# A change to a kernel

A Trainium2 kernel in raw Bass. Each change is traced through the code before it is run; then its result is given, and at the end why.

## The inputs

From the reference program:

~~~python
kernel_name = 'mk_audio_tower_d1_tok_audfeat768_r4_6ced37'
~~~

The reference program's inputs, by name, type and shape:

~~~text
x: float32 [64, 256, 128]
L0_tok_W: float32 [192, 2048]
L0_tok_b: float32 [192]
L0_tok_gamma: float32 [192]
L0_tok_beta: float32 [192]
L0_attn_ln_w: float32 [192]
L0_attn_ln_b: float32 [192]
L0_attn_W_in: float32 [192, 902]
L0_attn_conv_w: float32 [512, 4]
L0_attn_conv_b: float32 [512]
L0_attn_dt_bias: float32 [6]
L0_attn_A_log: float32 [6]
L0_attn_D: float32 [6]
L0_attn_rms_w: float32 [384]
L0_attn_W_out: float32 [384, 192]
L0_ffn_Wg: float32 [3, 192]
L0_ffn_W1: float32 [3, 192, 768]
L0_ffn_b1: float32 [3, 768]
L0_ffn_W2: float32 [3, 768, 192]
L0_ffn_b2: float32 [3, 192]
~~~

## The kernel

This version passes the check below. Parts that the changes do not touch are left out, as marked.

~~~python
from contextlib import ExitStack
import concourse.bass as bass
from concourse import mybir
F32 = mybir.dt.float32
F32R = mybir.dt.float32r
I32 = mybir.dt.int32
U32 = mybir.dt.uint32
ALU = mybir.AluOpType
ACT = mybir.ActivationFunctionType
AX = mybir.AxisListType
ds = bass.ds
EPS = 1e-5
LOG_MAX = 88.6
RATE_UNIT = 2.0 ** 64
DECAY_MAX = 1024.0
LOG1P_TERMS = [1 / 17, 1 / 15, 1 / 13, 1 / 11, 1 / 9, 1 / 7, 1 / 5, 1 / 3]
def need(eng, s, n):
    if isinstance(n, int) and n <= 0:
        return
    eng.wait_ge(s, n)
class Steps:
    def __init__(self, eng, s, per, index):
        self.eng, self.s, self.per, self.base, self.n = eng, s, per, index * per, 0
    def did(self, ins):
        self.n += 1
        assert self.n <= self.per
        ins.then_inc(self.s, 1)
    def settle(self):
        self.eng.wait_ge(self.s, self.base + self.n)
    def then(self, ins):
        self.did(ins)
        self.settle()
def audio_tower(nc, x, tok_W, tok_b, tok_gamma, tok_beta, ln_w, ln_b, W_in, conv_w, conv_b, dt_bias,
                A_log, D, rms_w, W_out, Wg, W1, b1, W2, b2, out):
    NSEQ, S, F = x.shape
    DM, KP = tok_W.shape
    PL = KP // F
    ST = PL // 2
    NP = (S - PL) // ST + 1
    BLK = S // ST
    SB = 128 // BLK
    T = SB * NP
    NG = NSEQ // (2 * SB)
    T2 = 2 * T
    DH = DM // 2
    DI = W_out.shape[0]
    NC = DI // 128
    H = D.shape[0]
    HD = DI // H
    NS = (conv_w.shape[0] - DI) // 2
    WI = W_in.shape[1]
    TAPS = conv_w.shape[1]
    NE, _, FF = W1.shape
    FC = FF // 128
    FH = FF // 2
    NTOK = NSEQ * NP
    NT = NSEQ // SB + NE - 1
    SLOTS = NT * SB
    ROW = DM + 2
    MISS = 4096
    CH = NC + 1
# ... lines 62 to 67 left out
    with ctx:
        def sb(name, shape, dt=F32, stack=ctx):
            return stack.enter_context(nc.sbuf_tensor(name, shape, dt))
        def sem(name):
            return ctx.enter_context(nc.semaphore(name))
        bank = [ctx.enter_context(nc.psum_tensor(f"bank{i}", [128, 512], F32)) for i in range(8)]
# ... lines 74 to 101 left out
        WT = sb("WT", [128, PL, 2 * DM], F32R)
        WIh = sb("WIh", [DH, 2, WI], F32R)
        WIl = sb("WIl", [DH, 2, WI], F32R)
        W1h = sb("W1h", [DH + 1, NE * 2 * FF], F32R)
        W1l = sb("W1l", [DH + 1, NE * 2 * FF], F32R)
        W2s = sb("W2s", [128, NE * FC, 2 * DM], F32R)
# ... lines 108 to 114 stand in the diff
        k4 = sb("k4", [NSEQ, NSEQ // SB])
# ... lines 116 to 121 stand in the diff
        xTl = sb("xTl", [128, 2, ST * 128], F32R, one)
        raw = ExitStack()
        wtraw = sb("wtraw", [DH, 2, KP], stack=raw)
        wiraw = sb("wiraw", [DH, 2, WI], stack=raw)
# ... lines 126 to 140 left out
        taps = sb("taps", [128, CH, T2], stack=one)
# ... lines 142 to 144 left out
        BC = sb("BC", [128, T2], stack=one)
# ... lines 146 to 163 left out
        st2 = sb("st2", [T, 2, 6], stack=one)
        mv2 = sb("mv2", [T, 2, 2], stack=one)
# ... lines 166 to 171 stand in the diff
        bTh = sb("bTh", [DH + 1, 2, 2 * T], F32R)
        bTl = sb("bTl", [DH + 1, 2, 2 * T], F32R)
        hg = sb("hg", [T, 2, FF])
# ... lines 175 to 195 stand in the diff
        bE = bank[2]
        bX = bank[3]
        bP = (bank[4], bank[5])
# ... lines 199 to 209 stand in the diff
        p_mask = sem("p_mask")
        p_idle = sem("p_idle")
# ... lines 212 to 215 left out
        t_wt = sem("t_wt")
        a_wt = sem("a_wt")
        v_wt = sem("v_wt")
        v_alog = sem("v_alog")
        v_wo = sem("v_wo")
        t_x = sem("t_x")
        a_xh = sem("a_xh")
# ... lines 223 to 230 stand in the diff
        t_dt = sem("t_dt")
        v_dtv = sem("v_dtv")
# ... lines 233 to 250 left out
        t_mean = sem("t_mean")
        v_mean = sem("v_mean")
# ... lines 253 to 273 left out
        EMB, EMB_READ, EMB_STAT = 4, 2, 4
        VLN, VLN_H0, VLN_STAT, VLN_XC, VLN_AN = 5, 1, 3, 4, 5
        LNP, LNP_RS0, LNP_H0, LNP_RS1, LNP_SKIP = 8, 2, 4, 7, 8
# ... lines 277 to 283 stand in the diff
        eD = (bank[5], bank[6])
        HT = FC // 2 * T
        R_SCORE, R_PICK, R_PLACE = 1, 2, 3
        VR_LOGIT = 3 + 3
        VR_CHOICE = VR_LOGIT + 4 + 2 * NE
# ... lines 289 to 294 stand in the diff
            eng.wait_ge(v_mean, NG)
        def tiles(eng, at, first):
            for s in range(first, 4):
                at(s, s % 2)
            with eng.Fori(0, (NT - 8) // 2) as m:
# ... lines 300 to 307 left out
        def turns(i, par):
            return (i - par) // 2
        def stage_two_pool(pool):
# ... lines 311 to 317 left out
            def at(s, par):
                if tile(s + 3):
                    i, p = s + 3, (par + 1) % 2
                    need(pool, v_b, left_by(i, 2))
                    gp.tensor_copy(idg[:, p:p + 1], idx[:, ds(i, 1)]).then_inc(p_id, 1)
# ... lines 323 to 328 left out
                if tile(s - 2):
                    i, p = s - 2, par
                    need(pool, c_s[p], 16 * turns(i, p))
                    gp.tensor_copy(ids[:, p:p + 1], idx[:, ds(i, 1)]).then_inc(p_is, 1)
# ... lines 333 to 338 left out
                        bounds_check=NTOK - 1, oob_is_err=False).then_inc(c_s[p], 16)
# ... lines 340 to 349 stand in the diff
                    need(act, t_h, left_by(s, 2))
                    ac.activation(hg[:, par, f * FH:(f + 1) * FH], eU[f][0:T, 0:FH], ACT.Gelu)\
                      .then_inc(a_gelu, 1)
                if tile(s + 1):
# ... lines 354 to 356 left out
                    ac.activation(bTh[0:DH, p, :], eB[0:DH, 0:2 * T], ACT.Copy).then_inc(a_b, 1)
# ... lines 358 to 367 left out
                    gelu(1)
# ... lines 369 to 375 stand in the diff
            st.then(ve.tensor_reduce(tcol[:, 0:1], tpos[:, :], AX.X, ALU.add))
            st.did(ve.tensor_scalar(tcol[:, 1:2], tcol[:, 0:1], float(MISS), None, ALU.add))
            dve.wait_ge(t_r, R_SCORE)
            st.then(ve.tensor_copy(lgt[:, 0, :], bank[3][0:NSEQ, 0:NE]))
            st.then(ve.tensor_reduce(sm[:, 0:1], lgt[:, 0, :], AX.X, ALU.max))
            st.then(ve.tensor_scalar(sm[:, 1:2], sm[:, 0:1], -1.0, None, ALU.mult))
# ... lines 382 to 413 left out
            spread = seq_of[:, :].unsqueeze(1).broadcast_to((T, NT, SB))
            st.did(ve.tensor_tensor(pick[:, :, :], bank[4][0:T, 0:SLOTS].rearrange("p (k q) -> p k q", q=SB),
                                    spread, ALU.mult))
            st.then(ve.tensor_tensor(pickw[:, :, :], bank[5][0:T, 0:SLOTS].rearrange("p (k q) -> p k q", q=SB),
                                     spread, ALU.mult))
            st.then(ve.tensor_reduce(idf[:, :], pick[:, :, :], AX.X, ALU.add))
# ... lines 420 to 425 stand in the diff
                dve.wait_ge(t_dn, i + 1)
                need(dve, c_s[p], 16 * turns(i, p))
                st.then(ve.tensor_tensor(res[:, p, :], eD[p][0:T, DM:2 * DM], b2c[:, ds(e * DM, DM)], ALU.add))
                st.then(ve.tensor_tensor(res[:, p, :], eD[p][0:T, 0:DM], res[:, p, :], ALU.add))
                st.did(ve.scalar_tensor_tensor(res[:, p:p + 1, :], res[:, p:p + 1, :], wt[:, ds(i, 1)],
                                               resid[:, ds(i, 1), :], ALU.mult, ALU.add))
            def at(s, par):
# ... lines 433 to 438 left out
                if tile(s + 2):
                    i, p = s + 2, par
                    dve.wait_ge(c_g[p], 16 * (turns(i, p) + 1))
# ... lines 442 to 454 left out
                          .then_inc(v_hl, 1)
# ... lines 456 to 462 stand in the diff
            last.then_inc(t_r, 1)
            pe.wait_ge(v_r, VR_CHOICE)
            te.matmul(bank[3][0:NSEQ, 8:8 + NE], tri[:, :], oh[:, 1, :], start=True, stop=True)
            te.matmul(bank[3][0:NSEQ, 16:16 + NE], ones[0:NSEQ, 0:NSEQ], oh[:, 1, :], start=True, stop=True)\
# ... lines 467 to 469 left out
            te.matmul(bank[5][0:T, 0:SLOTS], wcol[:, :], slot[:, :], start=True, stop=True).then_inc(t_r, 1)
            pe.wait_ge(v_r, VR_ALL)
            pe.wait_ge(p_clear, 3)
            pe.wait_ge(p_w1, 2 * 2 * NE)
            def at(s, par):
                def up(f, e):
                    need(pe, a_gelu, 2 * (s - 1) + f + 1)
                    n = 0
                    for c in range(2):
                        k = DH + c
                        w = ds(e * (2 * FF) + (c * FF + f * FH), FH)
                        for a, b in ((bTh, W1h), (bTh, W1l), (bTl, W1h)):
                            last = te.matmul(eU[f][0:T, 0:FH], a[0:k, par, c * T:(c + 1) * T], b[0:k, w],
                                             start=(n == 0), stop=(n == 5))
                            n += 1
                    last.then_inc(t_up, 1)
                if tile(s + 1):
# ... lines 487 to 489 left out
                    for c in range(2):
                        last = te.transpose(eB[0:DH, c * T:(c + 1) * T], bb[:, p, c * DH:(c + 1) * DH],
                                            ident[0:T, 0:T])
                    last.then_inc(t_b, 1)
# ... lines 494 to 497 left out
                if tile(s - 2):
# ... lines 499 to 506 left out
                    for c in range(FC):
                        if c > 0:
                            rest(c)
                        last = te.matmul(eD[p][0:T, 0:2 * DM], hTh[:, p, c * T:(c + 1) * T],
# ... lines 511 to 514 left out
                    last.then_inc(t_dn, 1)
                if tile(s - 1):
                    i, p = s - 1, (par + 1) % 2
                    for f in range(2):
                        pe.wait_ge(a_gelu, 2 * i + f + 1)
                        need(pe, v_hl, 2 * (i - 1) + f + 1)
                        for c in range(FC // 2):
                            last = te.transpose(eH[f][:, c * T:(c + 1) * T],
                                                hg[:, p, f * FH + c * 128:f * FH + (c + 1) * 128], ident[0:T, 0:T])
                        last.then_inc(t_h, 1)
# ... lines 525 to 528 left out
        def raw_weights_read(eng):
            eng.wait_ge(t_wt, PL // 2)
            eng.wait_ge(a_wi, 2)
            eng.wait_ge(v_wi, 1)
            eng.wait_ge(v_wo, NC + 1)
        def bodies(eng, body, first, end, last):
            for g in range(first):
                body(g)
            with eng.Fori(first, end) as g:
                body(g)
            for g in range(end, last + 1):
                body(g)
        def at_index(ap, k):
            return ap[k] if isinstance(k, int) else ap[ds(k, 1)].squeeze(0)
        def apart(eng):
            cell = idle[0:1, 0:1] if eng is nc.vector else idle[0:1, 1:2]
# ... lines 545 to 564 stand in the diff
                sp.dma_start(lnb[:, :], ln_b.rearrange("(c p) -> p c", p=DH)).then_inc(c_const, 16)
                sp.dma_start(cw[:, 0, :], conv_w[DI:DI + 128, :]).then_inc(c_const, 16)
                sp.dma_start(cw[:, 1:CH, :], conv_w[0:DI, :].rearrange("(c p) k -> p c k", p=128))\
                  .then_inc(c_const, 16)
                sp.dma_start(cb[:, 0:1], conv_b[DI:DI + 128].rearrange("(p a) -> p a", a=1))\
                  .then_inc(c_const, 16)
                sp.dma_start(cb[:, 1:CH], conv_b[0:DI].rearrange("(c p) -> p c", p=128)).then_inc(c_const, 16)
                sp.dma_start(rmsw[:, :], rms_w.rearrange("(c p) -> p c", p=128)).then_inc(c_const, 16)
                for half in range(2):
                    sp.dma_start(Dc[half * HD:(half + 1) * HD, :],
                                 D.rearrange("(c a) -> a c", a=2)[half, :].partition_broadcast(HD))\
                      .then_inc(c_const, 16)
                for c in range(2):
                    sp.dma_start(WgT[:, c, :], Wg[:, c * DH:(c + 1) * DH].rearrange("e p -> p e"))\
                      .then_inc(c_const, 16)
            w1_t = W1.rearrange("e (c p) f -> (e c) p f", p=DH)
            w2_t = W2.rearrange("e (c p) d -> p (e c) d", p=128)
            def load_experts(i):
                sp.dma_start(w1raw[0:DH, :], at_index(w1_t, i)).then_inc(c_w1, 16)
                sp.dma_start(w1raw[DH:DH + 1, :], b1[ds(i // 2, 1), :]).then_inc(c_w1, 16)
                sp.dma_start(w2raw[:, :, :], w2_t[:, ds(i * NE, NE), :]).then_inc(c_w2, 16)
            load_experts(0)
            hid_t = hid.rearrange("(k b n) r -> k n b r", b=SB, n=NP)
            def body(g):
# ... lines 589 to 591 left out
                if not isinstance(g, int) or g == 2:
                    sp.wait_ge(p_w1, 2 * (g - 1))
                    load_experts(g - 1)
                if live(g - 1):
                    q = g - 1
                    sp.wait_ge(a_si, CH * q + 1)
                    need(sp, t_sd, 4 * (q - 1) + 1)
                    sp.dma_start(CT[:, :], BC[NS:2 * NS, :]).then_inc(c_C, 16)
                if live(g - 3):
                    u = g - 3
                    sp.wait_ge(v_o, OV * u + OV_STAT)
                    sp.wait_ge(p_o, PO * u + PO_R)
# ... lines 604 to 609 stand in the diff
        def _(pool):
# ... lines 611 to 623 left out
            gp.affine_select(out=later[:, :], in_=ones[0:T, 0:NP], compare_op=ALU.is_gt, fill=0.0, base=0,
                             pattern=[[SB, NP]], channel_multiplier=-1).then_inc(p_mask, 1)
            gp.affine_select(out=tri[:, :], in_=ones[0:NSEQ, 0:NSEQ], compare_op=ALU.is_gt, fill=0.0, base=0,
                             pattern=[[1, NSEQ]], channel_multiplier=-1).then_inc(p_mask, 1)
            for dst, pattern, base, by_row in ((k4, [[SB, NSEQ // SB]], 0, 0), (iota_s, [[1, SLOTS]], 0, 0),
                                               (iota_t, [[1, NP]], 0, 0), (rowid, [[0, T]], -MISS, NP)):
# ... lines 630 to 661 stand in the diff
                pool.wait_ge(a_w1, 2 * i + 2)
                gp.tensor_tensor(W1l[:, ds(i * FF, FF)], w1raw[:, :],
                                 W1h[:, ds(i * FF, FF)].bitcast(F32), ALU.subtract).then_inc(p_w1, 1)
                gp.tensor_tensor(W2s[:, ds(i * NE, NE), DM:2 * DM], w2raw[:, :, :],
# ... lines 666 to 677 stand in the diff
                    need(pool, t_y, 2 * u)
                    gp.tensor_tensor(
                        mix[:, 1, :, :].rearrange("p h (n q) -> p h n q", q=SB),
                        score[:, 1, :].rearrange("p (n q) -> p n q", q=SB).unsqueeze(1)
                        .broadcast_to((T, H, NP, SB)),
# ... lines 683 to 689 stand in the diff
                    st.n = PO_RR
                    pool.wait_ge(v_o, OV * u + OV_STAT)
# ... lines 692 to 704 stand in the diff
                    pool.wait_ge(v_sp, SP * q + SP_DT)
                    need(pool, v_mix, 4 * (q - 1) + 3)
                    st.did(gp.tensor_tensor(dteye[:, :, :],
                                            eye[:, :].unsqueeze(1).broadcast_to((T, 2 * H, NP)),
                                            dt[:, :].unsqueeze(2).broadcast_to((T, 2 * H, NP)), ALU.mult))
                    pool.wait_ge(a_dt, 3 * q + 3)
                    need(pool, t_sd, 4 * (q - 1) + 2)
# ... lines 712 to 720 stand in the diff
            ac = nc.scalar
# ... lines 722 to 728 stand in the diff
                    act.wait_ge(t_x, 2 * k + h + 1)
                    need(act, t_emb, k - 1)
                    ac.activation(xTh[:, j, h * 512:(h + 1) * 512], bT[h][:, :], ACT.Copy).then_inc(a_xh, 1)
            def body(g):
# ... lines 733 to 738 left out
                if not isinstance(g, int) or 2 <= g <= 7:
# ... lines 740 to 743 left out
                    ac.activation(W2s[:, ds(i * NE, NE), 0:DM], w2raw[:, :, :], ACT.Copy).then_inc(a_w1, 1)
                if live(g - 1):
                    q = g - 1
                    act.wait_ge(t_xn, q + 1)
                    need(act, v_xn, q)
                    for c in range(2):
                        ac.activation(xnf[:, c, :], bX[0:DH, c * T2:(c + 1) * T2], ACT.Identity,
                                      bias=lnb[:, c:c + 1], scale=lnw[:, c:c + 1]).then_inc(a_xn, 1)
# ... lines 752 to 756 left out
                if live(g - 1):
# ... lines 758 to 762 left out
                    ac.activation(dtw[:, 1, :], dtw[:, 0, :], ACT.Exp, scale=-1.0).then_inc(a_dt, 1)
                    def start(i):
                        act.wait_ge(t_in, NCH * q + i + 1)
                        need(act, v_cv, 3 * CH * (q - 1) + 3 * (i + 1))
                        ac.activation(taps[:, i, :], bP[i % 2][:, 0:T2], ACT.Copy).then_inc(a_cv, 1)
                        need(act, a_si, CH * (q - 1) + i + 1)
                        ac.activation(acc[:, i, :], bP[i % 2][:, 0:T2], ACT.Identity, bias=cb[:, i:i + 1],
                                      scale=cw[:, i, TAPS - 1:TAPS]).then_inc(a_cv, 1)
# ... lines 771 to 797 left out
                if live(g - 1):
# ... lines 799 to 804 left out
                    ac.activation(dec[:, :], dtA[:, :, :].rearrange("p u h -> p (u h)"), ACT.Exp,
                                  scale=-RATE_UNIT).then_inc(a_dt, 1)
# ... lines 807 to 813 left out
            act.wait_ge(c_const, 16 * CONSTS)
# ... lines 815 to 820 left out
        def _(dve):
# ... lines 822 to 828 left out
            ve.tensor_copy(same[:, :].rearrange("p (n q) -> p n q", q=SB),
                           seq_of[:, :].unsqueeze(1).broadcast_to((T, NP, SB))).then_inc(v_mask, 1)
            ve.tensor_scalar(mean_of[:, :], seq_of[:, :], 1.0 / NP, None, ALU.mult).then_inc(v_mask, 1)
            dve.wait_ge(v_mask, 4)
            dve.wait_ge(p_idle, 1)
            dve.wait_ge(p_mask, 8)
# ... lines 835 to 841 stand in the diff
                    dve.wait_ge(a_xh, 2 * k + h + 1)
                    need(dve, t_emb, k - 1)
# ... lines 844 to 880 stand in the diff
                                        ALU.subtract, ALU.mult))
            def mixing_a(u):
                st = Steps(dve, v_mix, 4, u)
# ... lines 884 to 911 left out
            def average(u):
                dve.wait_ge(t_mean, u + 1)
                ve.tensor_copy(means[:, :, ds(2 * SB * u, 2 * SB)],
                               bX[0:DH, 0:4 * SB].rearrange("p (c s) -> p c s", c=2))\
                  .then_inc(v_mean, 1)
# ... lines 917 to 1009 left out
            def normed_rows(u):
                st = Steps(dve, v_o, OV, u)
                st.n = OV_STAT
                dve.wait_ge(p_o, PO * u + PO_R)
                need(dve, t_mean, u)
                for j in range(2):
# ... lines 1016 to 1029 stand in the diff
                    low(2 * g + 1, 1)
# ... lines 1031 to 1037 stand in the diff
                    gating_y(g - 2)
                if live(g - 1):
                    step_sizes(g - 1)
                if live(g - 3):
                    normed_rows(g - 3)
# ... lines 1043 to 1059 stand in the diff
                    for n in range(3 * CH, SP):
# ... lines 1061 to 1069 stand in the diff
              .then_inc(v_wi, 1)
            dve.wait_ge(c_const, 16 * CONSTS)
# ... lines 1072 to 1078 left out
            bodies(dve, body, 4, NG - 1, NG + 2)
            stage_two_dve(dve)
        @block.tensor
# ... lines 1082 to 1096 stand in the diff
                    need(pe, v_xl, 2 * (k - 1) + h + 1)
                    for r in range(4):
                        last = te.transpose(bT[h][:, r * 128:(r + 1) * 128],
# ... lines 1100 to 1105 stand in the diff
                    pe.wait_ge(v_xl, 2 * k + 2)
                    need(pe, v_emb, EMB * (k - 1) + EMB_READ)
                hi = xTh[:, j, :].rearrange("p (r s) -> p r s", s=128)
                lo = xTl[:, j, :].rearrange("p (r s) -> p r s", s=128)
                for t in range(*taps):
                    w = slice(t // ST * SB, t // ST * SB + T)
                    if t > 0:
                        te.matmul(bE[0:T, DM:2 * DM], lo[:, t % ST, w], WT[:, t, 0:DM],
                                  start=False, stop=False, skip_group_check=True)
                    last = te.matmul(bE[0:T, 0:2 * DM], hi[:, t % ST, w], WT[:, t, :],
                                     start=(t == 0), stop=(t == PL - 1), skip_group_check=True)
                    if t == 0:
                        te.matmul(bE[0:T, DM:2 * DM], lo[:, t % ST, w], WT[:, t, 0:DM],
                                  start=False, stop=False, skip_group_check=True)
# ... lines 1120 to 1126 stand in the diff
                    for c in range(2):
                        last = te.transpose(bX[0:DH, c * T2 + j * T:c * T2 + (j + 1) * T],
                                            xc[:, j, c * DH:(c + 1) * DH], ident[0:T, 0:T])
                last.then_inc(t_xn, 1)
            def step_size_inputs(q):
                if isinstance(q, int) and q == 0:
# ... lines 1133 to 1135 left out
                for j in range(2):
                    for c in range(2):
                        last = te.matmul(bX[0:T, 2 * T2 + j * H:2 * T2 + (j + 1) * H],
                                         xnf[:, c, j * T:(j + 1) * T], WDT[:, c, :],
                                         start=(c == 0), stop=(c == 1))
                last.then_inc(t_dt, 1)
            def project(q, chunks):
                pe.wait_ge(v_xn, q + 1)
                cols = [2 * DI] + [DI + 128 * i for i in range(NC)] + [128 * i for i in range(NC)]
                for i in chunks:
# ... lines 1146 to 1155 left out
                    for c in range(2):
                        for w, a in ((WIh, xnh), (WIh, xnl), (WIl, xnh)):
                            last = te.matmul(bIn[i][:, 0:T2], w[:, c, col:col + 128], a[:, c, :],
                                             start=(n == 0), stop=(n == 5))
                            n += 1
                    last.then_inc(t_in, 1)
            def prepare(u):
# ... lines 1163 to 1165 left out
                for j in range(2):
                    last = te.matmul(bX[0:T, j * T:(j + 1) * T], BC[0:NS, j * T:(j + 1) * T],
                                     CT[:, j * T:(j + 1) * T], start=True, stop=True)
                last.then_inc(t_sd, 1)
# ... lines 1170 to 1178 left out
                for j, b in enumerate((bP[1], bY[0])):
                    for c in range(NC):
                        last = te.transpose(b[0:T, c * 128:(c + 1) * 128], xs[:, c, j * T:(j + 1) * T],
                                            ident[:, :])
                    last.then_inc(t_sd, 1)
            def blend(u):
# ... lines 1185 to 1187 left out
                for c in range(NC):
                    y = bY[0][:, c * T2:(c + 1) * T2] if c < 2 else bY[1][:, 0:T2]
                    for j in range(2):
                        for half in range(2):
                            h = 2 * c + half
                            last = te.matmul(y[half * HD:(half + 1) * HD, j * T:(j + 1) * T],
                                             xtok[:, j, h * HD:(h + 1) * HD], mix[:, j, h, :],
                                             start=True, stop=True)
                    if c > 0:
                        last.then_inc(t_y, 1)
            def average(u):
# ... lines 1199 to 1201 left out
                pe.wait_ge(v_dtv, min(u + 3, NG) if isinstance(u, int) else u + 3)
                need(pe, v_mean, u)
                for j in range(2):
                    for c in range(2):
                        col = c * 2 * SB + j * SB
                        last = te.matmul(bX[0:DH, col:col + SB], bn[:, j, c * DH:(c + 1) * DH],
                                         mean_of[:, :], start=True, stop=True)
                last.then_inc(t_mean, 1)
            def emit(u):
# ... lines 1211 to 1217 left out
                for j in range(2):
                    for c in range(NC):
                        last = te.matmul(bP[0][0:T, 2 * DM + j:2 * DM + j + 1], gsq[:, c, j * T:(j + 1) * T],
                                         ones[:, 0:1], start=(c == 0), stop=(c == NC - 1))
                last.then_inc(t_out, 1)
            def body(g):
                if live(g - 2):
                    prepare(g - 2)
                if live(g):
                    embed(2 * g, 0)
# ... lines 1228 to 1230 left out
                    turn_x(2 * g + 2, 0, g + 1)
                if live(g - 2):
# ... lines 1233 to 1251 stand in the diff
                    emit(g - 2)
                if live(g + 1):
# ... lines 1254 to 1279 left out
~~~

## The check

Each version is built for the chip and then run in the instruction-level simulator with its race detector on. The run must end, and the outputs must be finite and agree with the reference within bounds. A version can fail by a data race, a semaphore race, a deadlock, NaN or inf, wrong values, a read of memory that it has not written, or a refusal by the build. The simulator fills memory that was never written with NaN and refuses most reads of bytes that still belong to an earlier tile.

## Change 1, to the kernel above

~~~diff
--- before.py
+++ after.py
@@ -108,7 +108,6 @@
         w1raw = sb("w1raw", [DH + 1, FF])
         w2raw = sb("w2raw", [128, NE, DM])
         WgT = sb("WgT", [DH, 2, NE])
-        b2c = sb("b2c", [T, NE * DM])
         skip = sb("skip", [T, 2 * NG, DM])
         means = sb("means", [DH, 2, NSEQ])
         tri = sb("tri", [NSEQ, NSEQ])
@@ -116,6 +115,21 @@
         iota_s = sb("iota_s", [NSEQ, SLOTS])
         iota_t = sb("iota_t", [T, NP])
         rowid = sb("rowid", [NSEQ, T])
+        lgt = sb("lgt", [NSEQ, 4, NE])
+        sm = sb("sm", [NSEQ, 8])
+        oh = sb("oh", [NSEQ, 6, NE])
+        over = sb("over", [NSEQ, NE, NSEQ // SB])
+        tpos = sb("tpos", [T, NP])
+        tcol = sb("tcol", [T, 2])
+        slot = sb("slot", [NSEQ, SLOTS])
+        wcol = sb("wcol", [NSEQ, T])
+        pick = sb("pick", [T, NT, SB])
+        pickw = sb("pickw", [T, NT, SB])
+        idf = sb("idf", [T, NT])
+        idx = sb("idx", [T, NT], U32)
+        wt = sb("wt", [T, NT])
+        ef = sb("ef", [NSEQ, 2, NT])
+        ei = sb("ei", [NSEQ, NT], I32)
         one = ExitStack()
         xraw = sb("xraw", [128, 2, ST * F], stack=one)
         xTh = sb("xTh", [128, 2, ST * 128], F32R, one)
@@ -166,6 +180,7 @@
         var2 = sb("var2", [T, 2], stack=one)
         bn = sb("bn", [T, 2, DM], stack=one)
         one.close()
+        b2c = sb("b2c", [T, NE * DM])
         rows = sb("rows", [T, 2, ROW])
         resid = sb("resid", [T, NT, DM])
         bb = sb("bb", [T, 2, DM])
@@ -175,21 +190,6 @@
         hTh = sb("hTh", [128, 2, FC * T], F32R)
         hTl = sb("hTl", [128, 2, FC * T], F32R)
         res = sb("res", [T, 2, DM])
-        lgt = sb("lgt", [NSEQ, 4, NE])
-        sm = sb("sm", [NSEQ, 8])
-        oh = sb("oh", [NSEQ, 6, NE])
-        over = sb("over", [NSEQ, NE, NSEQ // SB])
-        tpos = sb("tpos", [T, NP])
-        tcol = sb("tcol", [T, 2])
-        slot = sb("slot", [NSEQ, SLOTS])
-        wcol = sb("wcol", [NSEQ, T])
-        pick = sb("pick", [T, NT, SB])
-        pickw = sb("pickw", [T, NT, SB])
-        idf = sb("idf", [T, NT])
-        idx = sb("idx", [T, NT], U32)
-        wt = sb("wt", [T, NT])
-        ef = sb("ef", [NSEQ, 2, NT])
-        ei = sb("ei", [NSEQ, NT], I32)
         idg = sb("idg", [T, 2], U32)
         ids = sb("ids", [T, 2], U32)
         bT = (bank[0], bank[1])
@@ -199,11 +199,12 @@
         bY = (bank[6], bank[7])
         bIn = (bP[0], bP[1], bP[0], bP[1], bY[0], bY[1], bP[0])
         c_const = sem("c_const")
-        c_wt = sem("c_wt")
+        c_wt = [sem("c_wt0"), sem("c_wt1")]
         c_wi = sem("c_wi")
         c_x = [sem("c_x0"), sem("c_x1")]
         c_C = sem("c_C")
         c_w1 = sem("c_w1")
+        c_b2 = sem("c_b2")
         c_w2 = sem("c_w2")
         c_hid = sem("c_hid")
         p_ident = sem("p_ident")
@@ -223,8 +224,8 @@
         v_xl = sem("v_xl")
         t_emb = sem("t_emb")
         v_emb = sem("v_emb")
-        v_ln = sem("v_ln")
-        p_ln = sem("p_ln")
+        v_ln = [sem("v_ln0"), sem("v_ln1")]
+        p_ln = [sem("p_ln0"), sem("p_ln1")]
         t_xn = sem("t_xn")
         a_xn = sem("a_xn")
         v_xn = sem("v_xn")
@@ -277,7 +278,7 @@
         SP, SP_DT = 17, 15
         OV, OV_MS, OV_ROWS, OV_STAT = 10, 1, 8, 8
         PO, PO_RR, PO_R = 3, 1, 3
-        CONSTS = 18
+        CONSTS = 17
         eB = bank[0]
         eU = (bank[1], bank[2])
         eH = (bank[3], bank[4])
@@ -289,6 +290,9 @@
         VR_PLACE = VR_CHOICE + NE + 7
         VR_TILE = VR_PLACE + NE
         VR_ALL = VR_TILE + 5
+        def averages_done(eng):
+            eng.wait_ge(t_mean, NG)
+            eng.wait_ge(v_mean, NG)
         def stage_one_done(eng):
             eng.wait_ge(c_hid, 32 * NG)
             eng.wait_ge(t_mean, NG)
@@ -340,10 +344,11 @@
             tiles(pool, at, -3)
         def stage_two_act(act):
             ac = nc.scalar
-            stage_one_done(act)
+            averages_done(act)
             act.wait_ge(v_r, VR_LOGIT)
             ac.activation(lgt[:, 1, :], lgt[:, 0, :], ACT.Exp, bias=sm[:, 1:2], accum_out=sm[:, 2:3])\
               .then_inc(a_r, 1)
+            stage_one_done(act)
             def at(s, par):
                 def gelu(f):
                     act.wait_ge(t_up, 2 * s + f + 1)
@@ -369,7 +374,7 @@
             tiles(act, at, -1)
         def stage_two_dve(dve):
             ve = nc.vector
-            stage_one_done(dve)
+            averages_done(dve)
             dve.wait_ge(p_mask, 13)
             st = Steps(dve, v_r, VR_ALL, 0)
             st.then(ve.tensor_tensor(tpos[:, :], iota_t[:, :], eye[:, :], ALU.mult))
@@ -420,6 +425,8 @@
             st.did(ve.tensor_scalar(idx[:, :], idf[:, :], tcol[:, 1:2], None, ALU.add))
             st.then(ve.tensor_reduce(wt[:, :], pickw[:, :, :], AX.X, ALU.add))
             assert st.n == VR_ALL
+            stage_one_done(dve)
+            dve.wait_ge(c_b2, 16)
             def fin(i, p):
                 st = Steps(dve, v_fin, 3, i)
                 e = dve.value_load(ei[0:1, ds(i, 1)], min_val=0, max_val=NE - 1)
@@ -456,7 +463,7 @@
             tiles(dve, at, -2)
         def stage_two_pe(pe):
             te = nc.tensor
-            stage_one_done(pe)
+            averages_done(pe)
             pe.wait_ge(p_mask, 13)
             for c in range(2):
                 last = te.matmul(bank[3][0:NSEQ, 0:NE], means[:, c, :], WgT[:, c, :], start=(c == 0), stop=(c == 1))
@@ -545,20 +552,22 @@
             eng.tensor_tensor(cell, cell, cell, ALU.mult)
         def live(g):
             return not isinstance(g, int) or 0 <= g < NG
+        def is_last(g):
+            return isinstance(g, int) and g == NG - 1
         @block.sync
         def _(sp):
             x_t = x.rearrange("(k b) (m r) f -> k m b (r f)", b=SB, r=ST)
             def load_x(k, j):
                 need(sp, t_x, 2 * (k - 1))
                 sp.dma_start(xraw[:, j, :], at_index(x_t, k)).then_inc(c_x[j], 16)
-            sp.dma_start(wtraw[:, :, :], tok_W.rearrange("(c p) k -> p c k", p=DH)).then_inc(c_wt, 16)
+            for c in range(2):
+                sp.dma_start(wtraw[:, c, :], tok_W[c * DH:(c + 1) * DH, :]).then_inc(c_wt[c], 16)
             load_x(0, 0)
             load_x(1, 1)
             sp.dma_start(wiraw[:, :, :], W_in.rearrange("(c p) k -> p c k", p=DH)).then_inc(c_wi, 16)
             for dst, src in ((tokb, tok_b), (gamma, tok_gamma), (beta, tok_beta), (dtb, dt_bias),
                              (alog, A_log)):
                 sp.dma_start(dst[:, :], src.partition_broadcast(T)).then_inc(c_const, 16)
-            sp.dma_start(b2c[:, :], b2.rearrange("e d -> (e d)").partition_broadcast(T)).then_inc(c_const, 16)
             sp.dma_start(woraw[:, :, :], W_out.rearrange("(c p) d -> p c d", p=128)).then_inc(c_const, 16)
             with nc.allow_non_contiguous_dma(reason="small constants by partition"):
                 sp.dma_start(lnw[:, :], ln_w.rearrange("(c p) -> p c", p=DH)).then_inc(c_const, 16)
@@ -604,6 +613,8 @@
                     for j in range(2):
                         sp.dma_start(at_index(hid_t, 2 * u + j), hrow[:, j, :]).then_inc(c_hid, 16)
             bodies(sp, body, 3, NG - 1, NG + 2)
+            stage_one_done(sp)
+            sp.dma_start(b2c[:, :], b2.rearrange("e d -> (e d)").partition_broadcast(T)).then_inc(c_b2, 16)
             for p in range(2):
                 sp.wait_ge(c_s[p], 16 * (NT // 2))
         @block.gpsimd
@@ -630,32 +641,33 @@
                 gp.iota(dst[:, :], pattern=pattern, base=base, channel_multiplier=by_row,
                         allow_small_or_imprecise_dtypes=True).then_inc(p_mask, 1)
             raw_weights_read(pool)
-            def root_a(k, j):
-                st = Steps(pool, p_ln, LNP, k)
-                pool.wait_ge(v_emb, EMB * k + EMB_STAT)
+            def root_a(q, j):
+                st = Steps(pool, p_ln[j], LNP, q)
+                pool.wait_ge(v_emb, EMB * (2 * q + j) + EMB_STAT)
                 st.then(gp.tensor_tensor(rs0[:, j, 0:1], mv0[:, j, 1:2], eps[0:T, 0:1], ALU.add))
                 st.did(gp.tensor_tensor(rs0[:, j, 1:2], rs0[:, j, 0:1], neg_half[0:T, 0:1], ALU.pow))
                 assert st.n == LNP_RS0
-            def scale(k, j):
-                st = Steps(pool, p_ln, LNP, k)
+            def scale(q, j):
+                st = Steps(pool, p_ln[j], LNP, q)
                 st.n = LNP_RS0
-                pool.wait_ge(v_ln, VLN * k + VLN_H0)
+                pool.wait_ge(v_ln[j], VLN * q + VLN_H0)
                 st.then(gp.tensor_tensor(h0[:, j, :], h0[:, j, :], gamma[:, :], ALU.mult))
                 st.did(gp.tensor_tensor(h0[:, j, :], h0[:, j, :], beta[:, :], ALU.add))
                 assert st.n == LNP_H0
-            def root_b(k, j):
-                st = Steps(pool, p_ln, LNP, k)
+            def root_b(q, j):
+                st = Steps(pool, p_ln[j], LNP, q)
                 st.n = LNP_H0
-                pool.wait_ge(v_ln, VLN * k + VLN_STAT)
+                pool.wait_ge(v_ln[j], VLN * q + VLN_STAT)
                 st.then(gp.tensor_tensor(rs1[:, j, 0:2], mv1[:, j, 1:2].broadcast_to((T, 2)), var_k[0:T, :],
                                          ALU.mult))
                 st.then(gp.tensor_tensor(rs1[:, j, 0:2], rs1[:, j, 0:2], var_c[0:T, :], ALU.add))
                 st.did(gp.tensor_tensor(rs1[:, j, 2:4], rs1[:, j, 0:2], neg_half[0:T, :], ALU.pow))
                 assert st.n == LNP_RS1
-            def add_skip(k, j):
-                st = Steps(pool, p_ln, LNP, k)
+            def add_skip(q, j):
+                k = 2 * q + j
+                st = Steps(pool, p_ln[j], LNP, q)
                 st.n = LNP_RS1
-                pool.wait_ge(v_ln, VLN * k + VLN_AN)
+                pool.wait_ge(v_ln[j], VLN * q + VLN_AN)
                 st.did(gp.tensor_tensor(skip[:, ds(k, 1), :], h0[:, j:j + 1, :], an[:, j:j + 1, :], ALU.add))
                 assert st.n == LNP_SKIP
             def split_experts(i):
@@ -666,12 +678,12 @@
                                  W2s[:, ds(i * NE, NE), 0:DM].bitcast(F32), ALU.subtract).then_inc(p_w1, 1)
             def body(g):
                 if live(g - 1):
-                    scale(2 * (g - 1) + 1, 1)
+                    scale(g - 1, 1)
+                if live(g - 1):
+                    root_b(g - 1, 1)
                 if live(g - 3):
                     pool.wait_ge(v_o, OV * (g - 3) + OV_MS)
                     gp.tensor_tensor(rrms[:, :], msq[:, :], neg_half[0:T, :], ALU.pow).then_inc(p_o, 1)
-                if live(g - 1):
-                    root_b(2 * (g - 1) + 1, 1)
                 if live(g - 2):
                     u = g - 2
                     pool.wait_ge(v_mix, 4 * u + 3)
@@ -683,7 +695,7 @@
                         prod[:, H:2 * H, :].unsqueeze(3).broadcast_to((T, H, NP, SB)),
                         ALU.mult).then_inc(p_mix, 1)
                 if live(g - 1):
-                    add_skip(2 * (g - 1) + 1, 1)
+                    add_skip(g - 1, 1)
                 if live(g - 3):
                     u = g - 3
                     st = Steps(pool, p_o, PO, u)
@@ -692,13 +704,16 @@
                     st.then(gp.tensor_tensor(var2[:, :], mv2[:, :, 1], eps[0:T, :], ALU.add))
                     st.did(gp.tensor_tensor(hrow[:, :, DM + 1], var2[:, :], neg_half[0:T, :], ALU.pow))
                 if live(g):
-                    root_a(2 * g, 0)
-                    scale(2 * g, 0)
-                    root_b(2 * g, 0)
+                    root_a(g, 0)
+                    scale(g, 0)
+                if is_last(g):
+                    root_a(g, 1)
+                if live(g):
+                    root_b(g, 0)
                 if not isinstance(g, int) or 2 <= g <= 7:
                     split_experts(g - 2)
                 if live(g):
-                    add_skip(2 * g, 0)
+                    add_skip(g, 0)
                 if live(g - 1):
                     q = g - 1
                     st = Steps(pool, p_dt, 2, q)
@@ -712,9 +727,9 @@
                     st.did(gp.tensor_tensor(deceye[:, :, :],
                                             eye[:, :].unsqueeze(1).broadcast_to((T, 2 * H, NP)),
                                             dec[:, :].unsqueeze(2).broadcast_to((T, 2 * H, NP)), ALU.mult))
-                if live(g):
-                    root_a(2 * g + 1, 1)
-            bodies(pool, body, 3, NG, NG + 2)
+                if live(g) and not is_last(g):
+                    root_a(g, 1)
+            bodies(pool, body, 3, NG - 1, NG + 2)
             stage_two_pool(pool)
         @block.scalar
         def _(act):
@@ -722,7 +737,7 @@
             for r in range(PL // 2):
                 act.wait_ge(t_wt, r + 1)
                 ac.activation(WT[:, 2 * r:2 * r + 2, 0:DM],
-                              bank[2 + r % 4][:, 0:2 * DM].rearrange("p (t d) -> p t d", t=2),
+                              bank[r][:, 0:2 * DM].rearrange("p (t d) -> p t d", t=2),
                               ACT.Copy).then_inc(a_wt, 1)
             def high(k, j):
                 for h in range(2):
@@ -835,7 +850,7 @@
             for r in range(PL // 2):
                 dve.wait_ge(a_wt, r + 1)
                 ve.tensor_tensor(WT[:, 2 * r:2 * r + 2, DM:2 * DM],
-                                 bank[2 + r % 4][:, 0:2 * DM].rearrange("p (t d) -> p t d", t=2),
+                                 bank[r][:, 0:2 * DM].rearrange("p (t d) -> p t d", t=2),
                                  WT[:, 2 * r:2 * r + 2, 0:DM].bitcast(F32), ALU.subtract).then_inc(v_wt, 1)
             def low(k, j):
                 for h in range(2):
@@ -844,37 +859,38 @@
                     ve.tensor_tensor(xTl[:, j, h * 512:(h + 1) * 512], bT[h][:, :],
                                      xTh[:, j, h * 512:(h + 1) * 512].bitcast(F32), ALU.subtract)\
                       .then_inc(v_xl, 1)
-            def embed_a(k, j):
+            def embed_a(q, j):
+                k = 2 * q + j
                 st = Steps(dve, v_emb, EMB, k)
                 dve.wait_ge(t_emb, k + 1)
-                need(dve, p_ln, LNP * (k - 2) + LNP_RS0)
+                need(dve, p_ln[j], LNP * (q - 1) + LNP_RS0)
                 st.then(ve.tensor_tensor(emb[:, j, :], bE[0:T, DM:2 * DM], tokb[:, :], ALU.add))
                 st.then(ve.tensor_tensor(emb[:, j, :], bE[0:T, 0:DM], emb[:, j, :], ALU.add))
                 st.did(ve.bn_stats(st0[:, j, :], emb[:, j, :]))
                 st.settle()
                 apart(dve)
                 st.did(ve.bn_aggr(mv0[:, j, :], st0[:, j, :]))
-            def norm_a(k, j):
-                st = Steps(dve, v_ln, VLN, k)
-                dve.wait_ge(p_ln, LNP * k + LNP_RS0)
-                need(dve, p_ln, LNP * (k - 2) + LNP_SKIP)
+            def norm_a(q, j):
+                st = Steps(dve, v_ln[j], VLN, q)
+                dve.wait_ge(p_ln[j], LNP * q + LNP_RS0)
+                need(dve, p_ln[j], LNP * (q - 1) + LNP_SKIP)
                 st.did(ve.tensor_scalar(h0[:, j, :], emb[:, j, :], mv0[:, j, 0:1], rs0[:, j, 1:2],
                                         ALU.subtract, ALU.mult))
                 assert st.n == VLN_H0
-            def statistics_b(k, j):
-                st = Steps(dve, v_ln, VLN, k)
+            def statistics_b(q, j):
+                st = Steps(dve, v_ln[j], VLN, q)
                 st.n = VLN_H0
-                dve.wait_ge(p_ln, LNP * k + LNP_H0)
+                dve.wait_ge(p_ln[j], LNP * q + LNP_H0)
                 st.did(ve.bn_stats(st1[:, j, :], h0[:, j, :]))
                 st.settle()
                 apart(dve)
                 st.did(ve.bn_aggr(mv1[:, j, :], st1[:, j, :]))
                 assert st.n == VLN_STAT
-            def norm_b(k, j, g):
-                st = Steps(dve, v_ln, VLN, k)
+            def norm_b(q, j):
+                st = Steps(dve, v_ln[j], VLN, q)
                 st.n = VLN_STAT
-                dve.wait_ge(p_ln, LNP * k + LNP_RS1)
-                need(dve, t_xn, g)
+                dve.wait_ge(p_ln[j], LNP * q + LNP_RS1)
+                need(dve, t_xn, q)
                 st.did(ve.tensor_scalar(xc[:, j, :], h0[:, j, :], mv1[:, j, 0:1], rs1[:, j, 3:4],
                                         ALU.subtract, ALU.mult))
                 st.did(ve.tensor_scalar(an[:, j, :], h0[:, j, :], mv1[:, j, 0:1], rs1[:, j, 2:3],
@@ -1016,14 +1032,14 @@
                     st.did(ve.tensor_scalar(bn[:, j, :], hrow[:, j, 0:DM], hrow[:, j, DM:DM + 1],
                                             hrow[:, j, DM + 1:DM + 2], ALU.subtract, ALU.mult))
             def body(g):
+                if live(g - 1):
+                    statistics_b(g - 1, 1)
                 if live(g - 3):
                     mean_square(g - 3)
-                if live(g - 1):
-                    statistics_b(2 * (g - 1) + 1, 1)
                 if live(g - 2):
                     mixing_a(g - 2)
                 if live(g - 1):
-                    norm_b(2 * (g - 1) + 1, 1, g - 1)
+                    norm_b(g - 1, 1)
                 if live(g - 2):
                     mixing_b(g - 2)
                 if live(g):
@@ -1031,7 +1047,7 @@
                 if live(g - 3):
                     mixed_rows(g - 3)
                 if live(g):
-                    embed_a(2 * g, 0)
+                    embed_a(g, 0)
                 if live(g - 1):
                     low_x(g - 1)
                 if live(g - 2):
@@ -1043,17 +1059,20 @@
                 if live(g + 1):
                     low(2 * g + 2, 0)
                 if live(g):
-                    norm_a(2 * g, 0)
+                    norm_a(g, 0)
                 if live(g - 1):
                     convolve(g - 1, 0)
+                if is_last(g):
+                    embed_a(g, 1)
+                    norm_a(g, 1)
                 if live(g - 2):
                     gating_z(g - 2)
                 if live(g):
-                    statistics_b(2 * g, 0)
+                    statistics_b(g, 0)
                 if live(g - 1):
                     convolve(g - 1, 1)
                 if live(g):
-                    norm_b(2 * g, 0, g)
+                    norm_b(g, 0)
                 if live(g - 1):
                     convolve(g - 1, 2)
                     convolve(g - 1, 3)
@@ -1061,9 +1080,9 @@
                         softplus(g - 1, n)
                 if live(g - 3):
                     average(g - 3)
-                if live(g):
-                    embed_a(2 * g + 1, 1)
-                    norm_a(2 * g + 1, 1)
+                if live(g) and not is_last(g):
+                    embed_a(g, 1)
+                    norm_a(g, 1)
             low(0, 0)
             dve.wait_ge(a_wi, 1)
             ve.tensor_tensor(WIl[:, :, :], wiraw[:, :, :], WIh[:, :, :].bitcast(F32), ALU.subtract)\
@@ -1082,15 +1101,16 @@
         def _(pe):
             te = nc.tensor
             pe.wait_ge(p_ident, 2)
-            pe.wait_ge(c_wt, 16)
-            for r in range(PL // 2):
-                need(pe, v_wt, r - 3)
-                for t in range(2):
-                    for c in range(2):
-                        last = te.transpose(bank[2 + r % 4][:, (2 * t + c) * DH:(2 * t + c + 1) * DH],
+            for c in range(2):
+                pe.wait_ge(c_wt[c], 16)
+                for r in range(PL // 2):
+                    for t in range(2):
+                        last = te.transpose(bank[r][:, (2 * t + c) * DH:(2 * t + c + 1) * DH],
                                             wtraw[:, c, :].rearrange("p (f t) -> p t f", t=PL)[:, 2 * r + t, :],
                                             ident[0:DH, 0:DH])
-                last.then_inc(t_wt, 1)
+                    if c == 1:
+                        last.then_inc(t_wt, 1)
+            pe.wait_ge(v_wt, 2)
             def turn_x(k, j, g):
                 pe.wait_ge(c_x[j], 16 * (g + 1))
                 for h in range(2):
@@ -1100,6 +1120,8 @@
                                             xraw[:, j, (4 * h + r) * F:(4 * h + r + 1) * F], ident[:, :])
                     last.then_inc(t_x, 1)
             def embed(k, j, taps=(0, PL)):
+                if taps[0] == taps[1]:
+                    return
                 if isinstance(k, int) and k == 0:
                     pe.wait_ge(v_wt, PL // 2)
                 if taps[0] == 0:
@@ -1120,7 +1142,8 @@
                 if taps[1] == PL:
                     last.then_inc(t_emb, 1)
             def turn_norms(q):
-                pe.wait_ge(v_ln, VLN * (2 * q + 1) + VLN_XC)
+                for j in range(2):
+                    pe.wait_ge(v_ln[j], VLN * q + VLN_XC)
                 need(pe, v_mix, 4 * (q - 1) + 1)
                 need(pe, v_dtv, q)
                 for j in range(2):
@@ -1233,19 +1256,23 @@
                     blend(g - 2)
                 if live(g - 1):
                     step_size_inputs(g - 1)
+                cuts = (0, PL, PL, PL, PL) if is_last(g) else (0, 4, 7, 9, PL)
+                if live(g):
+                    embed(2 * g + 1, 1, (cuts[0], cuts[1]))
+                if live(g - 1):
                     project(g - 1, (0, 1))
                 if live(g):
-                    embed(2 * g + 1, 1, (0, 6))
+                    embed(2 * g + 1, 1, (cuts[1], cuts[2]))
                 if live(g - 1):
                     project(g - 1, (2, 3))
                 if live(g - 3):
                     average(g - 3)
                 if live(g):
-                    embed(2 * g + 1, 1, (6, 11))
+                    embed(2 * g + 1, 1, (cuts[2], cuts[3]))
                 if live(g - 1):
                     project(g - 1, (4, 5, 6))
                 if live(g):
-                    embed(2 * g + 1, 1, (11, PL))
+                    embed(2 * g + 1, 1, (cuts[3], cuts[4]))
                 if live(g - 2):
                     pe.wait_ge(a_z, NC * (min(g, NG) if isinstance(g, int) else g))
                 if live(g - 2):
~~~

### Trace

1. The hunks, in the diff's order.
 - `b2c` leaves the permanent area and is allocated after `one.close()`. The fifteen routing buffers, `lgt` to `ei`, become permanent, placed before `one`.
 - `c_wt` becomes two semaphores, `c_b2` is new, and `v_ln` and `p_ln` become pairs indexed by j. `CONSTS` goes from 18 to 17.
 - `averages_done` is new. Act, dve and pe enter stage two on it; act and dve call `stage_one_done` later, and dve also waits on `c_b2`.
 - sync loads `wtraw` in two halves and loads `b2c` after `stage_one_done(sp)`.
 - Pool steps take (q, j), `root_b(g - 1, 1)` moves ahead of `rrms`, the last group runs `root_a(g, 1)` early, and the loop end becomes NG-1.
 - The tok_W transposes use `bank[r]` instead of `bank[2 + r % 4]`, plus `pe.wait_ge(v_wt, 2)`.
 - DVE moves `statistics_b(g - 1, 1)` first and, in the last group, runs `embed_a(g, 1)` and `norm_a(g, 1)` early.
 - PE uses new embed cuts, and `turn_norms` waits on both `v_ln`.

2. Sizes. `bT[h]` holds four 128-wide taps and there are two halves, so ST=8 and PL=16. Split trips 2..7 give 2*NE=6, so NE=3, and chunks `ds(i * NE, NE)` over NE*FC give FC=6 and FF=768. A width DM=192 fits `2 * DM + j` within a bank. S=256 gives NP=31, SB=4, T=124, and NSEQ=64 gives NG=8, NT=18, SLOTS=72. These agree with `2 <= g <= 7` as the last split trip.

3. Space. Routing buffers per partition: 48+32+72+192+124+8+288+496+288+288+72+72+72+144+72 = 2268 bytes. `b2c` is 576*4 = 2304 bytes. The raw sizes held during stage one therefore shrink by 36 bytes. The total cannot be formed, because allocation lines are left out; the change is small.

4. Startup transposes. Banks r = 0..7 for PL//2 = 8, so the index stays in range. Columns run to 4*96 = 384, within 512. Does the c=1 transpose disturb the c=0 half in the same bank? The Trainium skill's PSUM page states that `first_mm` clears bits, not data, and that packed transposes in a bank are fine because nothing accumulates. `t_wt` rises only for c=1 and PE matmuls complete in program order, so act reads a full bank r.

5. PSUM reuse after startup. `turn_x` writes banks 0 and 1. DVE reads bank r after `a_wt` r+1 and raises `v_wt`, so `pe.wait_ge(v_wt, 2)` covers act's and DVE's reads of both banks. Banks 2 to 7 are next written from `embed(0, 0)` on, which waits `v_wt` PL//2 = 8. While PE fills bank r, act reads only lower banks. No collision.

6. `wtraw`. Each half is a [96, 2048] DMA on its own semaphore, and PE waits 16 on `c_wt[c]` before reading half c. Only one DMA raises each, so no mixed count. `raw_weights_read` still waits `t_wt` 8, which follows every transpose.

7. `CONSTS`. Remaining DMAs on `c_const`: 5 broadcasts, `woraw`, then lnw, lnb, two cw, two cb, rmsw (7), two Dc, two WgT. 5+1+7+2+2 = 17, which matches.

8. `b2c` overlaps which bytes? It now starts where `xraw` starts (8192 bytes per partition), so all 2304 bytes lie over `xraw`. Writers of `xraw` are the x DMAs, awaited by PE through `c_x`; readers are PE transposes, long before the last `average`. The DMA follows `stage_one_done(sp)`, which includes `t_mean` NG. The first read, in `fin`, follows `dve.wait_ge(c_b2, 16)`. Closed.

9. Early routing. Does anything before `stage_one_done` write overlapped memory? DVE's printed routing lines write tpos, tcol, lgt, sm, pick, pickw, idf, idx, wt, all permanent now; the buffers left under `one` are b2c, rows, resid, bb, bTh, bTl, hg, hTh, hTl, res, idg, ids, all tile-loop data. Act writes lgt and sm, then waits before hg and bTh. PE writes only PSUM. Lines 382 to 413 are left out; every other routing name was moved too. The head of `stage_two_pool` is left out and unchanged.

10. Banks for routing: bank 3 was `bX`, last read by DVE's `average`, covered by `v_mean` NG. Banks 4 and 5 were `bP`; `emit(7)` precedes `average(7)` on PE, and DVE's `mixed_rows(7)` and `normed_rows(7)` precede its copy. After VR_ALL and `p_clear`, the tile loop writes banks whose stage-one readers came earlier in that chain.

11. Split counters. For j=1, q=0: `norm_a` brings `v_ln[1]` to 1, `statistics_b` to 3, `norm_b` to 4 and 5; pool brings `p_ln[1]` to 2, 4, 7, 8. Trip q adds 5 and 8. The old k-2 is q-1 for the same j. Each counter has one engine and rises in order. Is j=0's `xc` still ordered before the transposes? `turn_norms` waits both at `VLN * q + VLN_XC`, so yes.

12. Buffer reuse, middle trip q=4. `embed_a(4, 1)` waits `p_ln[1]` 8*3+2 before replacing `mv0`; `norm_a` waits 8*3+8 before replacing `h0`; `norm_b` waits 8*4+7, above the previous SKIP, before replacing `an`, and `t_xn` 4 before replacing `xc`. `rs0[1]` was read by `norm_a(3, 1)`, whose increment pool awaited in `scale(3, 1)`. All hold.

13. Last group g=7: can the early j=1 work close a cycle? DVE reaches `embed_a(7, 1)` after `norm_a(7, 0)` and `convolve(6, 0)`. `convolve` needs chunks from `project(6, (0, 1))`, which on PE now follows the whole `embed(15, 1)`. That embed needs `low(15, 1)` and the bank read in `embed_a(7, 0)`, both earlier on DVE. `norm_a(7, 1)` needs pool's `root_a(7, 1)`, which stands behind `scale(7, 0)`, fed by `norm_a(7, 0)`, and behind `add_skip(6, 1)`, fed by `norm_b(6, 1)`. Pool then waits in `root_b(7, 0)` for `statistics_b(7, 0)`, which needs only `scale(7, 0)`. No cycle.

14. Agreement on which trip is last. DVE prints `bodies(dve, body, 4, NG - 1, NG + 2)`; pool now ends its loop at NG-1, so g=7 is an int and split 5 still runs. PE's `bodies` call is left out, but its `if live(g + 1)` around `turn_x(2 * g + 2, ...)` requires an int at g=7. Zero-length cuts return before any wait or increment, and `t_emb` rises once.

15. Ordinary trips. The (0,4) embed piece now precedes `project(g - 1, (0, 1))`. Projection already waited `v_xn`, from `low_x`, which is after `embed_a(g, 0)` on DVE, so the new piece asks for nothing later. The group lives alone in bank 2. Moving `statistics_b(g - 1, 1)` first needs only `scale(g - 1, 1)`, first on pool. `root_b` before `rrms` is fed by that same statistics call.

16. Weighing. No fault was found in the printed lines. The riskiest new access is the DMA into `b2c` over `xraw`; `stage_one_done(sp)` closes its write and `dve.wait_ge(c_b2, 16)` its read. The remaining risk is the small change in space and the omitted routing lines. A pass is forecast.

Verdict before the run: it passes the check (chance of passing: 87 in 100).

### Result

The version passed the check.

## Why change 1 passed

A near version deadlocked:

~~~text
DeadlockException: Deadlock detected!
simulate(): machine quiescent with 7 timeline(s) still parked — deadlock:
  Core 0: DVE waits for PL, PL waits for DVE.
  The program has branches, so an instruction said to be still to come may never run.
  Core 0: DVE is stuck at I-2472 (EventSemaphore, just before kernel.py:875): p_ln1 (Sem131) is 56 and must be >= 58. PL I-362 (TensorTensor, kernel.py:654) adds 1 on each pass of its loop, and PL is stuck in that loop at I-451; 13 more instructions would add to it.
[cut]
~~~

From that version to this one (the hunks that bear on the fault; 11 others are left out):

~~~diff
--- before.py
+++ after.py
@@ -704,14 +705,14 @@
                     st.did(gp.tensor_tensor(hrow[:, :, DM + 1], var2[:, :], neg_half[0:T, :], ALU.pow))
                 if live(g):
-                    root_a(2 * g, 0)
-                    scale(2 * g, 0)
+                    root_a(g, 0)
+                    scale(g, 0)
                 if is_last(g):
-                    root_a(2 * g + 1, 1)
+                    root_a(g, 1)
                 if live(g):
-                    root_b(2 * g, 0)
+                    root_b(g, 0)
                 if not isinstance(g, int) or 2 <= g <= 7:
                     split_experts(g - 2)
                 if live(g):
-                    add_skip(2 * g, 0)
+                    add_skip(g, 0)
                 if live(g - 1):
                     q = g - 1
@@ -728,6 +729,6 @@
                                             dec[:, :].unsqueeze(2).broadcast_to((T, 2 * H, NP)), ALU.mult))
                 if live(g) and not is_last(g):
-                    root_a(2 * g + 1, 1)
-            bodies(pool, body, 3, NG, NG + 2)
+                    root_a(g, 1)
+            bodies(pool, body, 3, NG - 1, NG + 2)
             stage_two_pool(pool)
         @block.scalar
@@ -1058,18 +1060,18 @@
                     low(2 * g + 2, 0)
                 if live(g):
-                    norm_a(2 * g, 0)
+                    norm_a(g, 0)
                 if live(g - 1):
                     convolve(g - 1, 0)
                 if is_last(g):
-                    embed_a(2 * g + 1, 1)
-                    norm_a(2 * g + 1, 1)
+                    embed_a(g, 1)
+                    norm_a(g, 1)
                 if live(g - 2):
                     gating_z(g - 2)
                 if live(g):
-                    statistics_b(2 * g, 0)
+                    statistics_b(g, 0)
                 if live(g - 1):
                     convolve(g - 1, 1)
                 if live(g):
-                    norm_b(2 * g, 0, g)
+                    norm_b(g, 0)
                 if live(g - 1):
                     convolve(g - 1, 2)
~~~

The place most likely to break is the last group, g = NG - 1. There DVE runs `norm_a(g, 1)` before `statistics_b(g, 0)`, so Pool must issue `root_a(g, 1)` before `root_b(g, 0)`. Pool does so only under `if is_last(g)`, and `is_last` is true only for a Python int. `bodies(pool, body, 3, NG - 1, NG + 2)` keeps that group out of the Fori, as DVE's `bodies(dve, body, 4, NG - 1, NG + 2)` does.

The near version had `bodies(pool, body, 3, NG, NG + 2)`. Its last live group, g = 7, stayed in the loop, where g is a loop value, so `root_a` for half 1 stayed at the end of the body. The message fits: `p_ln1` is 56 = 8*7 and must reach 58 = 8*7 + 2, which is `norm_a`'s LNP_RS0 wait for group 7. PL is stuck in its loop at I-451, likely `root_b`'s wait for `v_ln[0]`. That increment comes from `statistics_b`, queued on DVE behind the stuck `norm_a`.

The calls also pass `g` in place of `2 * g` and `2 * g + 1`; the near version's step bodies are not shown, but its 56 and 58 fit the same counts by q. The deciding rule, that the index of these Fori loops is not an int, comes from the code; the cycle comes from the message.

The trace in hindsight. The forecast was right. Steps 13 and 14 decided it: 13 put Pool's early `root_a(7, 1)` ahead of `root_b(7, 0)`, and 14 tied this to "pool now ends its loop at NG-1, so g=7 is an int".

Step 13 is false in "which needs only `scale(7, 0)`": `statistics_b(7, 0)` also stands on DVE behind `norm_a(7, 1)` and `gating_z(5)`. The first of these is the near version's cycle.

Step 2 gave NG=8; 56 = 8*7 supports it. Steps 9 and 10 rested on left-out routing and mixing lines, step 14 on PE's unseen `bodies` call and on the guard around `turn_x`, which it quotes although that line is left out. The pass settles, for the simulator, the space change, the reuse of `xraw`'s bytes by `b2c`, and those unseen lines.

To carry over. When a special order for one loop trip is chosen by a Python int test, check that every engine taking part peels that trip out of its hardware loop. Compare the end arguments of their `bodies` calls.
